# A change to a kernel

A Trainium2 kernel in raw Bass. Each change is traced through the code before it is run; then its result is given, and at the end why.

## The inputs

The reference program's inputs, by name, type and shape:

~~~text
x: float32 [8, 64, 1024]
ctx_2048: float32 [8, 1601, 1024]
mask_BxSx4224_bf0: bool [8, 64, 2112]
L0_xattn_wq: float32 [1024, 1024]
L0_xattn_wk: float32 [1024, 1024]
L0_xattn_wv: float32 [1024, 1024]
L0_xattn_wo: float32 [1024, 1024]
L0_attn_w_qkv: float32 [3072, 1024]
L0_attn_w_out: float32 [1024, 1024]
L0_ffn_Wg: float32 [8, 1024, 1024]
L0_ffn_Wu: float32 [8, 1024, 1024]
L0_ffn_Wd: float32 [8, 1024, 1024]
L0_ffn_Wr: float32 [1024, 8]
L0_ffn_temperature: float32 [1]
~~~

## The kernel

This version passes the check below. Parts that the changes do not touch are left out, as marked.

~~~python
import concourse.bass as bass
from concourse import mybir
from contextlib import ExitStack
F32 = mybir.dt.float32
F32R = mybir.dt.float32r
BF16 = mybir.dt.bfloat16
I32 = mybir.dt.int32
ALU = mybir.AluOpType
ACT = mybir.ActivationFunctionType
AX = mybir.AxisListType
P = 128
B, QL, D, KV = 8, 64, 1024, 1601
C = D // P
# ... lines 14 to 17 left out
HALF = 512
UNIT = 2048
RING = 4
AHEAD = RING - 1
MORE_RAW = 2
KFULL = 3 * HALF
KREM = KV - KFULL
KTAIL = KREM + 1
# ... lines 26 to 28 left out
FULL, KEY_LAST, VALUE_LAST, BLOCK = "full", "key_last", "value_last", "block"
def attention_units():
    blocks = iter(range(C))
    def stretch(what, b, extra):
        for u in range(7):
            yield what, b, u
            if u == (4 if what == "keys" else 2) and extra:
                yield "block", None, next(blocks)
    units = list(stretch("keys", 0, True))
    for s in range(B):
        if s + 1 < B:
            units += stretch("keys", s + 1, s < 6)
        units += stretch("values", s, s == 0)
    assert next(blocks, None) is None
    return units
ATTENTION = attention_units()
U_Q, U_K = 0, 4
U_KEYS0 = 8
U_WO = U_KEYS0 + len(ATTENTION)
LATE = 6
HALVES = {("keys", 7, 3): 0, ("keys", 7, 5): 1, ("values", 6, 0): 2, ("values", 6, 2): 3, ("values", 6, 6): 4,
          ("values", 7, 1): 5}
U_QKV = U_WO + 4
# ... lines 52 to 55 left out
W_FFN = U_FFN - U_WO + W_WO
# ... lines 57 to 77 left out
def released():
    silent, table = 0, []
    def unit(sem, value):
        nonlocal silent
        if sem is None:
# ... lines 83 to 95 left out
    for what, b, u in ATTENTION:
        if what == "block":
            unit("block_ready", u + 1)
        elif what == "keys":
# ... lines 100 to 113 left out
def landing_slots():
    slots, counts, before, used, last = [], [], [], {}, {}
    for k in range(U_FFN + NE * PER_EXPERT):
        if U_KEYS0 <= k < U_WO:
            slot = (k - U_KEYS0) % (RING + MORE_RAW)
        else:
            slot = k % RING
        before.append(last.get(slot, -1))
        last[slot] = k
# ... lines 123 to 126 left out
class Steps:
    def __init__(self, engine, sem):
        self.engine, self.sem, self.n, self.k, self.i, self.per = engine, sem, 0, 0, 0, 0
# ... lines 130 to 132 left out
    def wait(self):
        self.engine.wait_ge(self.sem, self.n + self.k + self.per * self.i)
    def loop(self, i, per):
        self.n, self.k, self.i, self.per = self.n + self.k, 0, i, per
    def end(self, turns):
        assert self.k == self.per, (self.k, self.per)
        self.n, self.k, self.i, self.per = self.n + self.per * turns, 0, 0, 0
def perceiver_block(nc, x_d, ctx_d, keys_d, tail_d, w_d, wr_d, temp_d, ident_d, rope_d, route_d, count_d, out_d):
    with ExitStack() as ctx:
        def sb(name, shape, dt=F32):
            return ctx.enter_context(nc.sbuf_tensor(name, shape, dt))
        def sem(name):
            return ctx.enter_context(nc.semaphore(name))
        new_k_d = nc.dram_tensor("new_keys_t", (B, P, C * QL), F32).ap()
        x_mid_d = nc.dram_tensor("x_mid", (P, TT * D), F32).ap()
        x_norm_d = nc.dram_tensor("x_norm", (TOK, D), F32).ap()
        ps = ctx.enter_context(nc.psum_tensor("ps", [P, 8, HALF], F32))
        raw = sb("raw", [P, RING, UNIT])
        hi = sb("hi", [P, RING, UNIT], F32R)
        lo = sb("lo", [P, RING, UNIT], F32R)
# ... lines 153 to 157 left out
        wr_hi = sb("wr_hi", [P, C, NE], F32R)
        wr_lo = sb("wr_lo", [P, C, NE], F32R)
        eps = sb("eps", [P, 1])
        stats = sb("stats", [P, TT, 2, 6])
        mv = sb("mv", [P, TT, 2])
        std = sb("std", [P, TT])
        rstd = sb("rstd", [P, TT])
        small = sb("small", [P, 15, TT * NE])
        item_w = sb("item_w", [P, TT, ITEMS])
        item_slot = sb("item_slot", [P, TT, ITEMS])
        meta = sb("meta", [P, 1 + MORE], I32)
        x = xq[:, 0:TT * D].rearrange("p (t d) -> p t d", t=TT)
        q = xq[:, :].rearrange("p (b c n) -> p b c n", b=B + 1, c=C)
        x_loaded = [sem(f"x_loaded{t}") for t in range(TT)]
        x_reloaded = sem("x_reloaded")
        x_mid_stored = sem("x_mid_stored")
        x_mid_loaded = [sem(f"x_mid_loaded{t}") for t in range(TT)]
        ident_loaded = sem("ident_loaded")
        router_loaded = sem("router_loaded")
        temp_loaded = sem("temp_loaded")
        landed = [sem(f"landed{s}") for s in range(RING + MORE_RAW)]
        new_landed = sem("new_landed")
        block_ready = sem("block_ready")
        block_copied = sem("block_copied")
        block_turned = sem("block_turned")
        new_v_copied = sem("new_v_copied")
        scaled_ready = sem("scaled_ready")
        new_p_ready = sem("new_p_ready")
        new_p_copied = sem("new_p_copied")
        early_copied = sem("early_copied")
        late_p_cleared = sem("late_p_cleared")
        late_ready = sem("late_ready")
        late_hi = sem("late_hi")
# ... lines 191 to 196 stand in the diff
        dve_step = sem("dve_step")
        eps_set = sem("eps_set")
        stats_ready = sem("stats_ready")
        std_ready = sem("std_ready")
        xn_ready = sem("xn_ready")
        ln_hi = sem("ln_hi")
        ln_turned = sem("ln_turned")
        ln_lo = sem("ln_lo")
        v_copied = sem("v_copied")
        kv_stored = [sem(f"kv_stored{s}") for s in range(2)]
        q_hi_done = sem("q_hi_done")
        q_split = sem("q_split")
        s_ready = sem("s_ready")
        lorow_ready = sem("lorow_ready")
        s_evac = sem("s_evac")
        negmax_ready = sem("negmax_ready")
        p_ready = sem("p_ready")
        pt_ready = sem("pt_ready")
        pt_hi_done = sem("pt_hi_done")
        pt_split = sem("pt_split")
        o_ready = sem("o_ready")
        rinv_ready = sem("rinv_ready")
        twice_built = sem("twice_built")
        o_norm = sem("o_norm")
        ot_ready = sem("ot_ready")
        ot_hi_done = sem("ot_hi_done")
        ot_split = sem("ot_split")
        tq_ready = sem("tq_ready")
        tq_evac = sem("tq_evac")
        hs_ready = sem("hs_ready")
        hs_used = sem("hs_used")
        hs_shifted = sem("hs_shifted")
# ... lines 229 to 270 left out
        with ExitStack() as phase:
# ... lines 272 to 276 left out
            new_v = pb("new_v", [P, TT, D])
# ... lines 278 to 291 left out
        with ExitStack() as phase:
            qk = pb("qk", [P, TT, 2 * D])
            sc = pb("head_scores", [P, 2, D])
# ... lines 295 to 302 left out
        with ExitStack() as phase:
            with ExitStack() as early:
                def eb(name, shape, dt=F32):
                    return early.enter_context(nc.sbuf_tensor(name, shape, dt))
                rows = eb("rows", [P, NT, D])
                y = eb("y", [P, NT, D])
# ... lines 309 to 318 left out
                member_b = eb("member_b", [P, TT * NE], BF16)
            pb("qk_space", [P, TT, 2 * D])
            h_hi = pb("h_hi", [P, C, H_COLS], F32R)
            h_lo = pb("h_lo", [P, C, H_COLS], F32R)
            pb("front_end", [P, 4 * D - 2 * C * H_COLS])
            count_c = pb("count_c", [P, 2 * P])
            earlier, ones = count_c[:, 0:P], count_c[:, P:2 * P]
            earlier_b, later_b, ones_b = (count_b[:, j, :] for j in range(3))
            route_c = pb("route_c", [P, ROUTE])
            places = route_c[:, 0:CAP]
            expert_ids = route_c[:, CAP:CAP + NE]
            earlier_expert = route_c[:, CAP + NE:CAP + NE + NE * NE]
            token_id, token_p, token_t = (route_c[:, CAP + NE + NE * NE + j * TT:CAP + NE + NE * NE + (j + 1) * TT]
                                          for j in range(3))
        silu = xq[:, TT * D:TT * D + 2 * CAP].rearrange("p (s n) -> p s n", s=2)
        spare = xq[:, TT * D:TT * D + 2 * TT * NE * NE].rearrange("p (s n) -> p s n", s=2)
        logits_t = xq[0:NE, TT * D:TT * D + TOK]
        xg = act_hi
        def xn_rows(n, t):
            if n == 2 and t >= 2:
                return qkt[:, :, :].rearrange("p (s c) n -> p s (c n)", s=2)[:, t - 2, :]
            return xn1[:, t, :] if n == 0 else xn2[:, t % 2, :]
        v = x
        free = released()
        release = {"gu_ready": gu_ready, "y_ready": y_ready, "out_ready": out_ready, "unit_used": unit_used,
                   "s_ready": s_ready, "o_ready": o_ready, "block_ready": block_ready}
        assert len(free) == U_FFN + NE * PER_EXPERT
        slots, counts, before = landing_slots()
        def raw_of(k):
            slot = slots[k] if k < len(slots) else k % RING
            return raw[:, slot, :] if slot < RING else raw_more[:, slot - RING, :]
        def landing(k):
            if k < len(slots):
# ... lines 352 to 364 stand in the diff
                    load(k, keys_d[b, u])
                    return
                whole = raw_of(k)[:, 0:C * (KTAIL + QL)]
                load(k, tail_d[b].rearrange("p c n -> p (c n)"), dst=whole[:, 0:C * KTAIL])
                if b == 0:
                    for j in range(2):
                        sp.wait_ge(kv_stored[j], 16 * 4)
                sp.dma_start(whole[:, C * KTAIL:], new_k_d[b]).then_inc(new_landed, 16)
            def load_values(k, b, u):
                if u < 6:
                    load(k, ctx_d[b, 2 * P * u:2 * P * (u + 1), :].rearrange("(p j) d -> p j d", j=2),
                         dst=raw_of(k).rearrange("p (j d) -> p j d", j=2))
                else:
                    load(k, ctx_d[b, KFULL:KV, :], dst=raw_of(k)[0:KREM, 0:D])
            def load_block(k, f):
                load(k, w_d[W_V + f // 2, :, (f % 2) * D:(f % 2 + 1) * D], dst=raw_of(k)[:, 0:D])
            for t in range(TT):
                sp.dma_start(x[:, t, :], x_d[t * P:(t + 1) * P, :]).then_inc(x_loaded[t], 16)
                if t == 0:
                    sp.dma_start(ident, ident_d).then_inc(ident_loaded, 16)
                if t == 1:
                    load(0, w_d[0])
            for k in range(1, RING):
                load(k, w_d[k])
            sp.dma_start(wr_raw[:, :, :], wr_d).then_inc(router_loaded, 16)
            sp.dma_start(temp, temp_d).then_inc(temp_loaded, 16)
            for k in range(RING, U_KEYS0):
                load(k, w_d[k])
            for n, (what, b, u) in enumerate(ATTENTION):
                if what == "keys":
                    load_keys(U_KEYS0 + n, b, u)
                elif what == "values":
                    load_values(U_KEYS0 + n, b, u)
                else:
                    load_block(U_KEYS0 + n, u)
            for k in range(RING):
                load(U_WO + k, w_d[W_WO + k])
            with sp.Fori(0, (U_FFN + NE * PER_EXPERT - U_WO) // RING - 1) as i:
                for k in range(RING):
                    load(U_WO + RING + k, w_d[4 * i + (W_WO + RING + k)], RING, i)
            sp.wait_ge(meta_ready, 1)
            more = sp.value_load(meta[0:1, 0:1], min_val=0, max_val=MORE)
            with sp.If(more > 0):
                with sp.Fori(0, more) as j:
                    e = sp.value_load(meta[0:1, bass.ds(j + 1, 1)], min_val=0, max_val=NE - 1)
                    for k in range(PER_EXPERT):
                        load(U_FFN + NE * PER_EXPERT + k, w_d[PER_EXPERT * e + (W_FFN + k)], PER_EXPERT, j)
            sp.wait_ge(scattered, 64 * NE + 16)
        @block.gpsimd
        def _(pool):
            for f in range(C):
# ... lines 416 to 421 stand in the diff
            pool.wait_ge(ot_split, B - LATE)
            pool.dma_start(rope_c[:, :], rope_d).then_inc(rope_loaded, 16)
            pool.wait_ge(xn_ready, 2 * TT)
            pool.dma_start(x_mid_d, xq[:, 0:TT * D]).then_inc(x_mid_stored, 16)
            pool.wait_ge(x_mid_stored, 16)
            for t in range(TT):
                pool.wait_ge(ho_ready, t + 1)
                pool.dma_start(x[:, t, :], x_mid_d[:, t * D:(t + 1) * D]).then_inc(x_mid_loaded[t], 16)
            pool.wait_ge(ho_split, TT)
            pool.dma_start(route_c[:, :], route_d).then_inc(route_loaded, 16)
            pool.dma_start(count_c[:, :], count_d).then_inc(count_loaded, 16)
            for t in range(TT):
                pool.wait_ge(xn_ready, 2 * TT + t + 1)
                pool.dma_start(x_norm_d[t * P:(t + 1) * P, :], xn_rows(2, t)).then_inc(x_norm_stored, 16)
            pool.dma_start(out_d.rearrange("(t p) d -> p t d", p=P), x[:, :, :]).then_inc(scattered, 16)
            def gather(e):
                pool.wait_ge(list_ready, e + 1)
                pool.sem_inc(pool_passed, 1)
                pool.wait_ge(x_norm_stored, 16 * TT)
                for n in range(NT):
                    pool.indirect_dma_start(rows[0:R, n, :], None, x_norm_d,
                                            bass.IndirectOffsetOnAxis(ap=source[0:R, n:n + 1], axis=0))\
                        .then_inc(gathered[n], 16)
            def scatter(e, parts=((0, 0), (0, 1), (1, 0), (1, 1))):
                for g, n in parts:
                    pool.wait_ge(y_done, 4 * e + (2 * g + n + 2))
                    pool.sem_inc(pool_passed, 1)
                    pool.wait_ge(scattered, 16)
                    pool.indirect_dma_start(out_d.rearrange("t (g d) -> (t g) d", g=2),
                                            bass.IndirectOffsetOnAxis(ap=target[0:R, g, n:n + 1], axis=0),
                                            y[0:R, n, g * HALF:(g + 1) * HALF], None, compute_op=ALU.add)\
                        .then_inc(scattered, 16)
            gather(0)
            for e in range(NE):
                if e + 1 < NE:
                    gather(e + 1)
                    scatter(e)
            scatter(NE - 1, ((0, 0), (0, 1), (1, 0)))
            pool.wait_ge(meta_ready, 1)
            more = pool.value_load(meta[0:1, 0:1], min_val=0, max_val=MORE)
            scatter(NE - 1, ((1, 1),))
            with pool.If(more > 0):
                with pool.Fori(0, more) as j:
                    gather(j + NE)
                    scatter(j + NE)
                    pool.wait_ge(scattered, 64 * j + (64 * (NE + 1) + 16))
        TURN_BANK = 2
        LIST_BANK = 5
        SUM_AT = (NCH - 8) * QL + 8
        FIRST_BANK = 7
        Y_BANK = (6, 2)
        LN_BANK = 4
        LOGITS_BANK = 3
        LOGITS_T_BANK = 2
        TQ_BANK, S_BANK, HO_BANK = 2, 6, 4
        P_BANK = (6, 6, 2, 6)
        TAIL_AT = (NCH - 1 - 8) * QL
        BLOCK_BANK, LATE_BANK, NEW_V_BANK, NEW_P_BANK = 3, 3, 4, 5
        def scores_at(j, rows):
# ... lines 481 to 513 stand in the diff
                kind = kind_of(k)
                at, value = landing(k)
                act.wait_ge(at, 16 * (per // RING) * i + value)
                if kind == KEY_LAST:
                    act.wait_ge(new_landed, 16 * (ATTENTION[k - U_KEYS0][1] + 1))
                if used:
                    act.wait_ge(*used)
                elif k >= RING:
                    name, value = free[k - RING + per]
                    grows = free[k - RING + 2 * per][1] - value
                    act.wait_ge(release[name], grows * i + (value - grows) if per else value)
                if kind == KEY_LAST:
                    (hi_a, hi_b), (raw_a, raw_b) = tail_parts(hi, k), tail_parts(raw, k)
                    act.activation(hi_a, raw_a, ACT.Copy)
                    act.activation(hi_b, raw_b, ACT.Copy).then_inc(hi_done, 1)
                    return
                act.activation(part(hi, k, kind), part(raw, k, kind), ACT.Copy).then_inc(hi_done, 1)
            def deviation(n, t):
                act.wait_ge(stats_ready, TT * n + t + 1)
                act.activation(std[:, t:t + 1], mv[:, t, 1:2], ACT.Sqrt, bias=eps[:, 0:1]).then_inc(std_ready, 1)
            def transposed_hi(n, t):
                for h in range(2):
                    j = 2 * t + h
                    act.wait_ge(ln_turned, 2 * TT * n + j + 1)
                    act.activation(act_hi[:, 4 * h:4 * h + 4, t * P:(t + 1) * P],
                                   ps[:, LN_BANK + j % 4, :].rearrange("p (c n) -> p c n", c=4),
                                   ACT.Copy).then_inc(ln_hi, 1)
            def logits_copy(t):
                act.wait_ge(logits_summed, t + 1)
                act.activation(logits_t[:, t * P:(t + 1) * P], ps[0:NE, LOGITS_T_BANK, t * P:(t + 1) * P],
                               ACT.Copy).then_inc(logits_out, 1)
            def norm(n):
                for t in range(TT):
# ... lines 547 to 572 left out
            def score_rows(s, j):
                at = j * HALF if j < 3 else KFULL - 1
                w = HALF if j < 3 else KTAIL + QL
# ... lines 576 to 580 left out
            def exps(s):
                rows = rows_of_step(s)
                act.wait_ge(negmax_ready, s + 1)
                act.activation(S[rows, :], S[rows, :], ACT.Exp, bias=nb[rows, :], scale=SCALE,
                               accum_out=sums[rows, :]).then_inc(p_ready, 1)
# ... lines 586 to 601 left out
                if s > 0:
                    act.wait_ge(ot_ready, s)
                else:
                    for j in range(2):
                        act.wait_ge(kv_stored[j], 16 * 4)
                act.activation(O[:, :], ps[:, 6:8, :].rearrange("p a n -> p (a n)"),
                               ACT.Copy, scale=rinv[:, s % 2:s % 2 + 1]).then_inc(o_norm, 1)
            def turned_copy(s):
                act.wait_ge(ot_ready, s + 1)
                view = ps[:, 6, :].rearrange("p (c n) -> p c n", c=C)
                if s < LATE:
                    act.wait_ge(q_split, s + 1)
                    act.activation(q[:, s, :, :], view, ACT.Copy).then_inc(early_copied, 1)
                else:
                    act.activation(act_hi[:, :, s * QL:(s + 1) * QL], view, ACT.Copy).then_inc(ot_hi_done, 1)
            def late(h):
                act.wait_ge(late_ready, h + 1)
                act.activation(half_tile(act_hi, h), ps[:, LATE_BANK, :].rearrange("p (c n) -> p c n", c=4),
                               ACT.Copy).then_inc(late_hi, 1)
            def block_copy(f):
                act.wait_ge(block_ready, f + 1)
                if f > 0:
                    act.wait_ge(block_turned, f)
                act.activation(block_t[:, :], ps[:, BLOCK_BANK, :], ACT.Copy).then_inc(block_copied, 1)
            def new_v_copy(f):
                act.wait_ge(block_turned, f + 1)
                act.activation(new_v[:, :, f * P:(f + 1) * P], ps[:, NEW_V_BANK, :].rearrange("p (t n) -> p t n", t=TT),
                               ACT.Copy).then_inc(new_v_copied, 1)
            def attention():
                copied = 0
                for n, (what, b, u) in enumerate(ATTENTION):
                    split(U_KEYS0 + n + AHEAD)
                    if n > 0 and ATTENTION[n - 1][0] == "block":
# ... lines 635 to 640 stand in the diff
                        if u == 3 and s >= 0:
                            weights_hi(s)
                        if u in (1, 3, 5):
                            score_rows(b, u // 2)
                        if u == 1 and s > 0:
                            turned_copy(s - 1)
                        if u == 6:
                            score_rows(b, 3)
# ... lines 649 to 655 stand in the diff
                            turned_copy(s - 1)
                            weights_hi(s)
                        if u == 1 and s + 2 < B:
                            q_hi(s + 2)
                        if u == 2 and copied < blocks_before(n):
                            new_v_copy(copied)
                            copied += 1
                        if u == 3:
                            new_weights(s)
                            if s + 1 < B:
                                exps(s + 1)
                        if u == 6:
                            attended(s)
                    before_this = HALVES.get(ATTENTION[n - 1])
                    if before_this is not None:
                        late(before_this)
                assert copied == C
            for k in range(U_Q, U_KEYS0):
                split(k + AHEAD)
                if k == U_KEYS0 - 3:
                    act.wait_ge(evacuated, O_QK + C)
                    q_hi(0)
                    q_hi(1)
            attention()
            split(U_WO + 3)
            turned_copy(B - 1)
            split(U_QKV)
            split(U_QKV + 1)
            norm(1)
            for k in range(U_QKV + 2, U_QKV + 12):
                split(k)
            def v_copy(n):
                act.wait_ge(out_ready, O_QKV + 16 + n + 1)
# ... lines 689 to 758 left out
                                   ps[:, TURN_BANK + b, 0:2 * CAP].rearrange("p (c n) -> p c n", c=2),
                                   ACT.Copy).then_inc(xg_hi, 1)
            def item(e, u0, first, more):
                if first:
                    for k in range(AHEAD):
                        split(u0 + k, PER_EXPERT, e)
                    turned_hi(e)
                for k in range(PER_EXPERT):
                    if more or k + AHEAD < PER_EXPERT:
                        split(u0 + k + AHEAD, PER_EXPERT, e, used=(gu_ready, 8 * e + 1) if k == 0 else None)
                    if k < 8:
                        act.wait_ge(gu_ready, 8 * e + (k + 1))
                        act.activation(silu[:, k % 2, :], ps[:, k % 2, 0:CAP], ACT.Silu).then_inc(silu_done, 1)
                    if k == 7 and more:
                        turned_hi(e + 1)
                    if k in (9, 11):
                        g = (k - 9) // 2
                        act.wait_ge(target_ready, e + 1)
                        for n in range(NT):
                            act.wait_ge(y_ready, 4 * e + (2 * g + n + 1))
                            act.activation(y[0:R, n, g * HALF:(g + 1) * HALF], ps[0:R, Y_BANK[g] + n, :], ACT.Copy,
                                           scale=target_w[0:R, n:n + 1]).then_inc(y_done, 1)
            turned_hi(0)
            with act.Fori(0, NE - 1) as e:
                item(e, U_FFN, False, True)
            item(NE - 1, U_FFN, False, False)
            act.wait_ge(meta_ready, 1)
            more = act.value_load(meta[0:1, 0:1], min_val=0, max_val=MORE)
            with act.If(more > 0):
                with act.Fori(0, more) as j:
                    item(j + NE, U_FFN, True, False)
        @block.vector
        def _(dve):
# ... lines 792 to 803 stand in the diff
                steps.done(dve.bn_stats(stats[:, t, h, :], x[:, t, h * HALF:(h + 1) * HALF]))
            def moments(t, first=0):
                for h in range(first, 2):
                    half_stats(t, h)
                steps.wait()
                dve.bn_aggr(mv[:, t, :], stats[:, t, :, :].rearrange("p h n -> p (h n)")).then_inc(stats_ready, 1)
            def normalise(n, t):
                dve.wait_ge(std_ready, TT * n + t + 1)
                steps.done(dve.reciprocal(rstd[:, t:t + 1], std[:, t:t + 1]))
                steps.wait()
                if t >= 2 and n == 1:
                    dve.wait_ge(ln_turned, 2 * TT * n + 2 * (t - 2) + 2)
                dve.tensor_scalar(xn_rows(n, t), x[:, t, :], mv[:, t, 0:1], rstd[:, t:t + 1],
                                  ALU.subtract, ALU.mult).then_inc(xn_ready, 1)
            def transposed_lo(n, t):
                for h in range(2):
                    j = 2 * t + h
                    to = (slice(None), slice(4 * h, 4 * h + 4), slice(t * P, (t + 1) * P))
                    dve.wait_ge(ln_hi, 2 * TT * n + j + 1)
                    dve.tensor_tensor(act_lo[to], ps[:, LN_BANK + j % 4, :].rearrange("p (c n) -> p c n", c=4),
                                      act_hi[to], ALU.subtract).then_inc(ln_lo, 1)
            dve.memset(eps[:, :], EPS).then_inc(eps_set, 1)
            for t in range(2):
                dve.wait_ge(x_loaded[t], 16)
                moments(t)
            normalise(0, 0)
            normalise(0, 1)
            split(0)
            transposed_lo(0, 0)
            transposed_lo(0, 1)
            for t in range(2, TT):
                dve.wait_ge(x_loaded[t], 16)
                moments(t)
# ... lines 837 to 843 left out
            dve.tensor_tensor(wr_lo[:, :, :], wr_raw[:, :, :], wr_hi[:, :, :], ALU.subtract).then_inc(wr_split, 1)
            def q_lo(s):
                dve.wait_ge(q_hi_done, s + 1)
                dve.tensor_tensor(qs[:, s % 2, :, QL:P], q[:, s, :, :], qs[:, s % 2, :, 0:QL],
                                  ALU.subtract).then_inc(q_split, 1)
            def score_add(s, j):
                rows = rows_of_step(s)
                w = HALF if j < 3 else KTAIL + QL
# ... lines 852 to 862 left out
            def weights_lo(s):
                for h, (a, e) in enumerate(((0, 8), (8, NCH - 1))):
                    dve.wait_ge(pt_hi_done, 2 * s + h + 1)
                    dve.tensor_tensor(pt[:, a:e, QL:P], ps[:, 4 + h, 0:(e - a) * QL].rearrange("p (k n) -> p k n", n=QL),
                                      pt[:, a:e, 0:QL], ALU.subtract).then_inc(pt_split, 1)
# ... lines 868 to 872 left out
            def turned_lo(s):
# ... lines 874 to 876 left out
                dve.tensor_tensor(act_lo[to], ps[:, 6, :].rearrange("p (c n) -> p c n", c=C), act_hi[to],
                                  ALU.subtract).then_inc(ot_split, 1)
            def late(h):
                dve.wait_ge(late_hi, h + 1)
                dve.tensor_tensor(half_tile(act_lo, h), ps[:, LATE_BANK, :].rearrange("p (c n) -> p c n", c=4),
                                  half_tile(act_hi, h), ALU.subtract).then_inc(late_split, 1)
            def attention():
                for n, (what, b, u) in enumerate(ATTENTION):
                    split(U_KEYS0 + n + AHEAD)
                    if what == "keys":
# ... lines 887 to 895 left out
                    elif what == "values":
# ... lines 897 to 904 left out
                    before_this = HALVES.get(ATTENTION[n - 1])
                    if before_this is not None:
# ... lines 907 to 913 left out
            for k in range(U_Q, U_KEYS0):
# ... lines 915 to 925 left out
                if k == U_KEYS0 - 2:
# ... lines 927 to 929 left out
            split(U_WO + 3)
# ... lines 931 to 957 left out
            def rope(g, t, i):
# ... lines 959 to 971 left out
                dve.tensor_tensor(qk[:, t, bass.ds(i * D + g * HALF, HALF)], a, b, ALU.add).then_inc(evacuated, 1)
# ... lines 973 to 980 left out
            def heads_scores(t):
# ... lines 982 to 989 left out
                dve.tensor_tensor(s3, s3, hmx.unsqueeze(2).to_broadcast([P, H, DH]),
                                  ALU.subtract).then_inc(hs_shifted, 1)
# ... lines 992 to 1000 left out
            def heads_out(t):
                dve.wait_ge(ho_hi, t + 1)
                to = [a[:, :, t * P:(t + 1) * P].rearrange("p c (b n) -> p b c n", b=2) for a in (act_lo, act_hi)]
                dve.tensor_tensor(to[0], ps[:, HO_BANK:HO_BANK + 2, :].rearrange("p b (c n) -> p b c n", c=C), to[1],
                                  ALU.subtract).then_inc(ho_split, 1)
# ... lines 1006 to 1046 left out
            dve.tensor_tensor(later_b, ones, earlier, ALU.subtract)
# ... lines 1048 to 1058 left out
            dve.scalar_tensor_tensor(out=sm(4), in0=sm(3), scalar=CENTER, in1=sm(8),
                                     op0=ALU.subtract, op1=ALU.max).then_inc(dist_ready, 1)
# ... lines 1061 to 1082 left out
            dep(dve.tensor_tensor(sm3(2), rank3, sm3(1), ALU.subtract))
# ... lines 1084 to 1106 left out
            def three_parts(items, rest):
                w = item_w[:, :, items]
                dep(dve.tensor_copy(token_w[:, :, items, 2], w))
                dep(dve.tensor_tensor(rest, w, token_w[:, :, items, 2], ALU.subtract))
                dep(dve.tensor_copy(token_w[:, :, items, 3], rest))
                dep(dve.tensor_tensor(token_w[:, :, items, 4], rest, token_w[:, :, items, 3], ALU.subtract))
# ... lines 1113 to 1125 left out
            def overflow():
# ... lines 1127 to 1137 left out
                for a in range(2):
                    steps.done(dve.tensor_scalar(over[:, a, :, :], item_slot[:, :, 0:NE], float(CAP * (a + 1)), None,
                                                 ALU.subtract))
# ... lines 1141 to 1175 left out
            def turned_lo(e):
                for b in range(4):
                    dve.wait_ge(xg_hi, 4 * e + (b + 1))
                    dve.tensor_tensor(xg[:, 2 * b:2 * b + 2, CAP:2 * CAP],
                                      ps[:, TURN_BANK + b, 0:2 * CAP].rearrange("p (c n) -> p c n", c=2),
                                      xg[:, 2 * b:2 * b + 2, 0:CAP], ALU.subtract).then_inc(xg_done, 1)
            def item(e, u0, first, more):
# ... lines 1183 to 1189 left out
                for k in range(PER_EXPERT):
                    if more or k + AHEAD < PER_EXPERT:
                        split(u0 + k + AHEAD, PER_EXPERT, e)
                    if k < 8:
                        dve.wait_ge(silu_done, 8 * e + (k + 1))
                        steps.done(dve.tensor_tensor(silu[:, k % 2, :], ps[:, k % 2, CAP:2 * CAP],
                                                     silu[:, k % 2, :], ALU.mult))
                        steps.wait()
                        steps.done(dve.tensor_copy(h_hi[:, k, 0:CAP], silu[:, k % 2, :]))
                        steps.wait()
                        dve.tensor_tensor(h_lo[:, k, 0:CAP], silu[:, k % 2, :], h_hi[:, k, 0:CAP],
                                          ALU.subtract).then_inc(h_split, 1)
                    if k == 1 and more:
                        build_list(e + 1, bass.ds(e + 1, 1))
                    if k == 3 and more:
                        take_list(e + 1)
                    if k == 7 and more:
                        turned_lo(e + 1)
                    if k == 8 and not more and not first:
                        overflow()
            turned_lo(0)
            with dve.Fori(0, NE - 1) as e:
                steps.loop(e, 22)
                item(e, U_FFN, False, True)
                steps.end(NE - 1)
            item(NE - 1, U_FFN, False, False)
            more = dve.value_load(meta[0:1, 0:1], min_val=0, max_val=MORE)
            with dve.If(more > 0):
                with dve.Fori(0, more) as j:
                    steps.loop(j, 22)
                    item(j + NE, U_FFN, True, False)
                    steps.end(0)
# ... lines 1222 to 1228 stand in the diff
                return pe.matmul(out, a_lo, b_hi, start=False, stop=last)
            def norm(n, t):
                if n == 0 and t == 0:
                    pe.wait_ge(ident_loaded, 16)
                pe.wait_ge(xn_ready, TT * n + t + 1)
                for h in range(2):
                    j = 2 * t + h
                    if j >= 4:
                        pe.wait_ge(ln_lo, 2 * TT * n + j - 3)
                    for c in range(4):
                        ins = pe.transpose(ps[:, LN_BANK + j % 4, c * P:(c + 1) * P],
                                           xn_rows(n, t)[:, (4 * h + c) * P:(4 * h + c + 1) * P], ident)
                    ins.then_inc(ln_turned, 1)
            def stationary_unit(k, out, wait, per=0, i=0):
                unit_ready(k, per, i)
                for j in range(2):
                    wait(j)
                    for c in range(C):
                        at = slice(j * D + c * P, j * D + (c + 1) * P)
                        ins = three(ps[:, out(j), :], hi[:, k % RING, at], lo[:, k % RING, at],
                                    act_hi[:, c, :], act_lo[:, c, :], c == 0, c == C - 1)
                    yield ins
            def projection(u0, base, first_bank=4, per=0, i=0, out_per=0, before=lambda half, t: None):
                for g in range(2):
                    bank = (first_bank + 4 * g) % 8
                    for half in range(2):
                        k = u0 + 2 * g + half
                        ins = None
                        unit_ready(k, per, i)
                        for t in range(TT):
                            if g == 0:
                                before(half, t)
                            if half == 0:
                                pe.wait_ge(evacuated, base + 4 * g + t - 7 + out_per * i)
                            for c in range(4):
# ... lines 1264 to 1266 left out
                                ins = three(ps[:, bank + t, :], act_hi[:, cc, rows], act_lo[:, cc, rows],
                                            hi[:, k % RING, cols], lo[:, k % RING, cols], cc == 0, cc == C - 1)
# ... lines 1269 to 1272 left out
            def chunk(u0, out, g, t, bank):
                for half in range(2):
                    k = u0 + 2 * g + half
                    unit_ready(k)
                    for c in range(4):
# ... lines 1278 to 1280 left out
                        ins = three(ps[:, bank, :], act_hi[:, cc, rows], act_lo[:, cc, rows],
                                    hi[:, k % RING, cols], lo[:, k % RING, cols], cc == 0, cc == C - 1)
                ins.then_inc(out_ready, 1)
            def half_tokens(j, h):
                cols = slice(h * TOK // 2, (h + 1) * TOK // 2)
                for c in range(C):
                    at = slice(j * D + c * P, j * D + (c + 1) * P)
                    ins = three(ps[:, j, cols], hi[:, 0, at], lo[:, 0, at], act_hi[:, c, cols], act_lo[:, c, cols],
# ... lines 1289 to 1301 left out
            for k in range(1, U_KEYS0):
# ... lines 1303 to 1307 left out
            def score_block(s, u, k):
# ... lines 1309 to 1321 left out
                w = HALF if u < 6 else KTAIL + QL
                for c in range(n):
                    cc = 4 * (u % 2) + c
                    for b, buf in enumerate((hi, lo)):
                        ins = pe.matmul(scores_at(j, slice(0, P)), qs[:, s % 2, cc, :], buf[:, k % RING, c * w:(c + 1) * w],
# ... lines 1327 to 1336 left out
            def turn_weights(s):
                pe.wait_ge(p_ready, s + 1)
                for kc in range(NCH - 1):
                    n = P if kc < 12 else KREM
# ... lines 1341 to 1383 left out
            def value_block(f, k):
# ... lines 1385 to 1389 left out
                for c in range(C):
                    at = slice(c * P, (c + 1) * P)
                    ins = three(ps[:, BLOCK_BANK, :], hi[:, k % RING, at], lo[:, k % RING, at],
# ... lines 1393 to 1403 left out
            def values(s, u, k):
# ... lines 1405 to 1415 left out
                for j in range(2 if u < 6 else 1):
                    kc = 2 * u + j
                    rows = slice(0, P if kc < 12 else KREM)
                    for h in range(2):
                        at = slice(j * D + h * HALF, j * D + (h + 1) * HALF)
                        for b, buf in enumerate((hi, lo)):
                            ins = pe.matmul(ps[:, 6 + h, :], pt[rows, kc, :], buf[rows, k % RING, at],
# ... lines 1423 to 1427 left out
            def attention():
                turned_blocks = 0
                for n, (what, b, u) in enumerate(ATTENTION):
                    k = U_KEYS0 + n
                    if what == "block":
                        value_block(u, k)
                    elif what == "keys":
# ... lines 1435 to 1445 left out
                    else:
# ... lines 1447 to 1450 left out
                        if u in (1, 6) and turned_blocks < blocks_before(n):
# ... lines 1452 to 1456 left out
                    if (what, b, u) in HALVES:
                        late(HALVES[what, b, u])
# ... lines 1459 to 1462 left out
            for t in range(TT):
# ... lines 1464 to 1467 left out
                chunk(U_WO, O_WO, 0, t, t)
            for t in range(TT):
                pe.wait_ge(evacuated, O_WO + t + 1)
                chunk(U_WO, O_WO, 1, t, t)
# ... lines 1472 to 1479 left out
            def heads_t(t):
# ... lines 1481 to 1486 left out
                for w in range(2):
                    for c in range(C):
                        ins = pe.transpose(ps[:, TQ_BANK + 2 * w + c // 4, (c % 4) * P:(c % 4 + 1) * P],
                                           qk[:, t, w * D + c * P:w * D + (c + 1) * P], ident)
# ... lines 1491 to 1642 left out
            def item(e, u0, first, more):
# ... lines 1644 to 1648 left out
                for f in range(8):
# ... lines 1650 to 1655 left out
                    for j in range(2):
                        for c in range(C):
                            if f == 0 and j == 0 and c % 2 == 0:
                                pe.wait_ge(xg_done, 4 * e + (c // 2 + 1))
                            at = slice(j * D + c * P, j * D + (c + 1) * P)
                            ins = three(ps[:, f % 2, j * CAP:(j + 1) * CAP], hi[:, k % RING, at], lo[:, k % RING, at],
# ... lines 1662 to 1668 left out
                for g in range(2):
                    for half in range(2):
# ... lines 1671 to 1678 left out
                        for n in range(NT):
                            for c in range(4):
# ... lines 1681 to 1683 left out
                                ins = three(ps[:, Y_BANK[g] + n, :], h_hi[:, cc, rows_of], h_lo[:, cc, rows_of],
                                            hi[:, k % RING, cols], lo[:, k % RING, cols], cc == 0, cc == C - 1)
# ... lines 1686 to 1702 left out
def kernel(**inputs):
# ... lines 1704 to 1707 left out
    def stationary(w):
        return w.reshape(C, P, -1, P).transpose(2, 1, 0, 3).reshape(-1, P, D)
# ... lines 1710 to 1714 left out
    qkv = g["L0_attn_w_qkv"].reshape(4, 3, D // 4, D)
# ... lines 1716 to 1718 left out
    units += [moving(qkv[:, n].reshape(D, D).T) for n in (0, 2, 1)]
# ... lines 1720 to 1725 left out
    in_pairs = context[:, :KFULL].reshape(B, 6, P, 2, D).transpose(0, 1, 3, 2, 4).reshape(B, KFULL, D)
    keys = in_pairs.reshape(B, 3, HALF, 2, 4, P).transpose(0, 1, 3, 5, 4, 2).reshape(B, 6, P, UNIT)
    tail = context[:, KFULL - 1:].reshape(B, KTAIL, C, P).transpose(0, 3, 2, 1)
# ... lines 1729 to 1746 left out
    arrays = {
        "x_in": g["x"].reshape(TOK, D),
        "context": context,
        "keys": keys,
# ... lines 1751 to 1761 left out
    args = [nc.dram_tensor(k, v.shape, F32, kind="ExternalInput").ap() for k, v in arrays.items()]
    out = nc.dram_tensor("out", (TOK, D), F32, kind="ExternalOutput").ap()
    perceiver_block(nc, *args, out)
    r = _run(nc, [arrays], core_ids=[0])
    return r.results[0]["out"].reshape(B, QL, D)
~~~

## The check

Each version is built for the chip and then run in the instruction-level simulator with its race detector on. The run must end, and the outputs must be finite and agree with the reference within bounds. A version can fail by a data race, a semaphore race, a deadlock, NaN or inf, wrong values, a read of memory that it has not written, or a refusal by the build. The simulator fills memory that was never written with NaN and refuses most reads of bytes that still belong to an earlier tile. The race detector takes semaphore waits and drains, with what follows from them, as order. Queue order serves between TensorE's matmuls and transposes, except in the row-tile case below; on another engine it does not order a compute instruction's write after an earlier compute instruction's read, whatever the distance. It also counts as data races, when nothing orders them, two engines on one PSUM bank and 32-partition quadrant, reads included; two matmuls from different row tiles of one tiling mode into one bank and quadrant; and two Pool instructions in which different Q7 cores both read or both write the same 16 partitions, the cores being counted from each operand's start partition. A wait on an engine's compute instruction covers its earlier compute instructions. Most reads of SBUF or PSUM bytes last written under another tensor's name are refused, padding included.

## Change 1, to the kernel above

~~~diff
--- before.py
+++ after.py
@@ -191,6 +191,7 @@
         late_split = sem("late_split")
         hi_done = sem("hi_done")
         lo_done = sem("lo_done")
+        tail_lo = sem("tail_lo")
         unit_used = sem("unit_used")
         out_ready = sem("out_ready")
         evacuated = sem("evacuated")
@@ -352,13 +353,45 @@
                 return landed[slots[k]], 16 * counts[k]
             u = k - PER_EXPERT
             return landed[slots[u]], 16 * (counts[u] + PER_EXPERT // RING)
+        def part(buf, k, kind):
+            whole = raw_of(k) if buf is raw else buf[:, k % RING, :]
+            if kind == KEY_LAST:
+                return whole[:, 0:C * (KTAIL + QL)]
+            if kind == VALUE_LAST:
+                return whole[0:KREM, 0:D]
+            if kind == BLOCK:
+                return whole[:, 0:D]
+            return whole
+        def half_tile(buf, h):
+            return buf[:, 4 * (h % 2):4 * (h % 2) + 4, (h // 2) * P:(h // 2 + 1) * P]
+        def blocks_before(n):
+            return sum(what == "block" for what, _, _ in ATTENTION[:n])
+        def tail_parts(buf, k):
+            whole = part(buf, k, KEY_LAST)
+            if buf is raw:
+                return (whole[:, 0:C * KTAIL].rearrange("p (c n) -> p c n", c=C),
+                        whole[:, C * KTAIL:].rearrange("p (c n) -> p c n", c=C))
+            by_chunk = whole.rearrange("p (c n) -> p c n", c=C)
+            return by_chunk[:, :, 0:KTAIL], by_chunk[:, :, KTAIL:]
+        def tails_before(k):
+            return sum(kind_of(m) in (KEY_LAST, VALUE_LAST) for m in range(U_KEYS0, min(k, U_WO)))
+        def kind_of(k):
+            if not U_KEYS0 <= k < U_WO:
+                return FULL
+            what, b, u = ATTENTION[k - U_KEYS0]
+            if what == "block":
+                return BLOCK
+            return FULL if u < 6 else (KEY_LAST if what == "keys" else VALUE_LAST)
         block = ctx.enter_context(nc.Block())
         @block.sync
         def _(sp):
             def load(k, src, per=0, i=0, dst=None):
                 last = before[k] if k < len(slots) else k - RING
                 if last >= 0:
-                    sp.wait_ge(lo_done, last + 1 + per * i)
+                    if kind_of(last) in (KEY_LAST, VALUE_LAST):
+                        sp.wait_ge(tail_lo, tails_before(last + 1))
+                    else:
+                        sp.wait_ge(lo_done, last + 1 - tails_before(last) + per * i)
                 sp.dma_start(raw_of(k) if dst is None else dst, src).then_inc(landing(k)[0], 16)
             def load_keys(k, b, u):
                 if u < 6:
@@ -416,6 +449,19 @@
                 pool.wait_ge(evacuated, O_QK + C + f + 1)
                 pool.dma_start(new_k_d[:, :, f * QL:(f + 1) * QL].rearrange("b p n -> p b n"),
                                kvs[:, f % 2, :].rearrange("p (b n) -> p b n", b=B)).then_inc(kv_stored[f % 2], 16)
+            for n in range(len(ATTENTION)):
+                k = U_KEYS0 + n
+                kind = kind_of(k)
+                if kind not in (KEY_LAST, VALUE_LAST):
+                    continue
+                pool.wait_ge(hi_done, k + 1)
+                if kind == KEY_LAST:
+                    (lo_a, lo_b), (raw_a, raw_b), (hi_a, hi_b) = (tail_parts(a, k) for a in (lo, raw, hi))
+                    pool.tensor_tensor(lo_a, raw_a, hi_a, ALU.subtract)
+                    pool.tensor_tensor(lo_b, raw_b, hi_b, ALU.subtract).then_inc(tail_lo, 1)
+                else:
+                    pool.tensor_tensor(part(lo, k, kind), part(raw, k, kind), part(hi, k, kind),
+                                       ALU.subtract).then_inc(tail_lo, 1)
             pool.wait_ge(q_split, B)
             pool.wait_ge(o_ready, B)
             pool.dma_start(x[:, :, :], x_d.rearrange("(t p) d -> p t d", p=P)).then_inc(x_reloaded, 16)
@@ -481,33 +527,6 @@
             return ps[rows, j, 0:HALF] if j < 3 else ps[rows, 5, TAIL_AT:TAIL_AT + KTAIL + QL]
         def rows_of_step(s):
             return slice(QL * (s % 2), QL * (s % 2 + 1))
-        def part(buf, k, kind):
-            whole = raw_of(k) if buf is raw else buf[:, k % RING, :]
-            if kind == KEY_LAST:
-                return whole[:, 0:C * (KTAIL + QL)]
-            if kind == VALUE_LAST:
-                return whole[0:KREM, 0:D]
-            if kind == BLOCK:
-                return whole[:, 0:D]
-            return whole
-        def half_tile(buf, h):
-            return buf[:, 4 * (h % 2):4 * (h % 2) + 4, (h // 2) * P:(h // 2 + 1) * P]
-        def blocks_before(n):
-            return sum(what == "block" for what, _, _ in ATTENTION[:n])
-        def tail_parts(buf, k):
-            whole = part(buf, k, KEY_LAST)
-            if buf is raw:
-                return (whole[:, 0:C * KTAIL].rearrange("p (c n) -> p c n", c=C),
-                        whole[:, C * KTAIL:].rearrange("p (c n) -> p c n", c=C))
-            by_chunk = whole.rearrange("p (c n) -> p c n", c=C)
-            return by_chunk[:, :, 0:KTAIL], by_chunk[:, :, KTAIL:]
-        def kind_of(k):
-            if not U_KEYS0 <= k < U_WO:
-                return FULL
-            what, b, u = ATTENTION[k - U_KEYS0]
-            if what == "block":
-                return BLOCK
-            return FULL if u < 6 else (KEY_LAST if what == "keys" else VALUE_LAST)
         @block.scalar
         def _(act):
             def split(k, per=0, i=0, used=None):
@@ -635,6 +654,8 @@
                         block_copy(ATTENTION[n - 1][2])
                     if what == "keys":
                         s = b - 1
+                        if u == 0 and s == 0:
+                            exps(0)
                         if u == 0 and copied < blocks_before(n):
                             new_v_copy(copied)
                             copied += 1
@@ -649,7 +670,6 @@
                             if b == 0:
                                 new_v_copy(copied)
                                 copied += 1
-                                exps(0)
                     elif what == "values":
                         s = b
                         if u == 0 and s == B - 1:
@@ -792,12 +812,9 @@
             steps = Steps(dve, dve_step)
             def split(k, per=0, i=0):
                 kind = kind_of(k)
+                if kind in (KEY_LAST, VALUE_LAST):
+                    return
                 dve.wait_ge(hi_done, k + 1 + per * i)
-                if kind == KEY_LAST:
-                    (lo_a, lo_b), (raw_a, raw_b), (hi_a, hi_b) = (tail_parts(a, k) for a in (lo, raw, hi))
-                    dve.tensor_tensor(lo_a, raw_a, hi_a, ALU.subtract)
-                    dve.tensor_tensor(lo_b, raw_b, hi_b, ALU.subtract).then_inc(lo_done, 1)
-                    return
                 dve.tensor_tensor(part(lo, k, kind), part(raw, k, kind), part(hi, k, kind),
                                   ALU.subtract).then_inc(lo_done, 1)
             def half_stats(t, h):
@@ -1222,7 +1239,10 @@
         @block.tensor
         def _(pe):
             def unit_ready(k, per=0, i=0):
-                pe.wait_ge(lo_done, k + 1 + per * i)
+                if kind_of(k) in (KEY_LAST, VALUE_LAST):
+                    pe.wait_ge(tail_lo, tails_before(k + 1))
+                else:
+                    pe.wait_ge(lo_done, k + 1 - tails_before(k) + per * i)
             def three(out, a_hi, a_lo, b_hi, b_lo, first, last):
                 pe.matmul(out, a_hi, b_hi, start=first, stop=False)
                 pe.matmul(out, a_hi, b_lo, start=False, stop=False)
~~~

### Trace

1. The hunks, in order.
- New semaphore `tail_lo`.
- `part`, `half_tile`, `blocks_before`, `tail_parts`, `kind_of` move above the block; `tails_before` is new.
- SP `load` waits on `tail_lo` for a tail unit, otherwise on `lo_done` less the tails.
- Pool gains a loop of subtracts from `raw` and `hi` into `lo`, which increment `tail_lo`.
- The old helper copies are removed.
- ACT `exps(0)` moves from keys 0, u=6 to keys 1, u=0.
- DVE `split` returns at once for tails.
- PE `unit_ready` chooses its semaphore in the same way as SP.

2. Do the counts agree? Keys 0 takes n=0..7 (block at n=5, tail at n=7), so units 8..15 with the tail at 15. Keys 1 also has a block, with its tail at n=15, unit 23. Values 0 starts at n=16 (unit 24): u=0,1,2, block at n=19, then u=3..6, tail at n=23, unit 31.
- Unit 14: `lo_done >= 14 + 1 - 0` = 15, and DVE has done units 0..14, which is 15 increments.
- Unit 15: `tails_before(16)` = 1, Pool's first increment.
- Unit 16: 16 + 1 - 1 = 16 increments, units 0..14 and 16. Exact.
- Unit 24: 25 - 2 = 23, since 15 and 23 are absent. Exact.
- Last unit, values 7 u=6, `U_WO-1`: `tails_before(U_WO)` = 16, and there are 8 key and 8 value tails.
- Units from `U_WO` on: `min(k, U_WO)` fixes the subtraction at 16, and `per * i` grows as before, because the dynamic loops hold no tails.

3. Can SP overwrite a raw slot that Pool still reads? Unit 15 lies in slot (15-8)%6 = 1. The next user of slot 1 is unit 21, with `before[21]` = 15, so SP waits `tail_lo >= 1`. Unit 16 is in slot 2; unit 22 waits for 16. At the handover, `load(U_WO + k)` takes `before`, the last true user of that slot, and picks the semaphore by its kind. For `k >= len(slots)` the last unit is `k - RING`, which is FULL. ACT's read of raw is covered too, since both low-part producers wait for `hi_done`.

4. Is the new write of `lo` ordered after PE's reads of the old unit? Pool waits `hi_done, k + 1`. For unit 15, ACT waits for the release of unit 11, by PE, before it writes `hi` slot 3 and increments. Pool therefore inherits that order for `lo` slot 3. DVE's write of unit 11 into `lo` preceded PE's use of it. The next writer of slot 3 is unit 19: DVE waits `hi_done >= 20`, ACT had waited for the release of 15, and PE had waited `tail_lo >= 1` before its reads. The same chain protects `hi` slot 3 from ACT while Pool reads it. Value tails use this chain with rows 0:65 only.

5. Are two subtracts and one increment enough for keys? `lo_a` covers columns 0:66 of each chunk and `lo_b` columns 66:130; 8 × 130 = 1040 of 2048 elements. They are disjoint, and neither reads what the other writes. The Trainium skill's GPSIMD reference warns that consecutive Pool instructions are no barrier between Q7 cores. Every operand here starts at partition 0, so each core keeps its own 16 partitions, and a wait on the second instruction covers the first. Nothing on the Pool queue consumes `lo`.

6. Are the operands legal? All three are SBUF tensors, and no PSUM operand appears. The key-tail views have three dimensions and the value-tail views two, with unit inner step, at 4-byte elements. 65 partitions from 0 need no special start. DVE computed the same F32R output from the same inputs, and the elementwise path on Pool computes in fp32. Low parts keep their values.

7. Who writes the bytes first? ACT waits `landed` and, for KEY_LAST, `new_landed` at 16*(b+1); Pool reads after `hi_done`, hence after both DMAs. Can the next `new_landed` DMA be in flight by then? Unit 23's load comes after SP's wait for `before[23]` = 17, `lo_done` of unit 17, which implies `hi_done >= 18`, so ACT has passed its wait for unit 15. The semaphore stays unambiguous.

8. Can Pool's queue position deadlock? Ahead of the loop stand the eight `kv_stored` DMAs, waiting for `evacuated` from the projection stage. SP already waits for both counts of 64 before it loads unit 15's new keys, so Pool has issued them. Behind the loop stands the x reload, which waits `o_ready, B`; that needs PE through values 7, and so all 16 tails. The loop delays nothing that attention needs. ACT's `split(18)` runs at n=7 and needs unit 14's release; no cycle arises.

9. The moved `exps(0)`: at n=8 ACT first runs `split(U_KEYS0 + 11)` = unit 19, needing unit 15's release. PE gives it after the tail scores, waiting on `tail_lo` and not on `p_ready` for step 0 in that unit. Then ACT waits `negmax_ready >= 1`. The DVE lines that produce it are left out, but the wait itself is unchanged. At n=7 `new_v_copy` raises `copied` to 1 and `blocks_before(8)` = 1, so no copy is due at n=8 and the new order swaps nothing there. `exps(0)` still precedes `score_rows(1, 0)` at u=1, `weights_hi(0)` at u=3, and `exps(1)` in values 0. `S` rows 0:64 are next written by step 2, much later. A PE wait for `p_ready` in keys 1, u=0 would come after unit 15's release, so ACT could still reach `exps(0)`.

10. Which orders vanish with the DVE subtracts? DVE no longer waits `hi_done` for a tail three units ahead, and PE no longer learns DVE progress from `lo_done` at a tail. At unit 15, the old `lo_done >= 16` meant DVE had reached `split` in iteration n=4; unit 14's wait already gives n=3. Does the tail score write in bank 5, columns 256:386, need that step? The other bank-5 reader shown in the attention stage is `weights_lo`, whose reads come with u≥3 because `weights_hi` runs there. The old wait reached only the start of that iteration, so it could not have covered them; another wait had to. Lines 1309 to 1321, which would hold it, are left out. For DVE, the printed consumers carry `pt_hi_done`, `q_hi_done` and `late_hi` of their own. The omitted DVE lines remain a residual risk.

11. Later aliases: may the attention phase's buffers be reused while Pool reads `raw_more`? PE waits `tail_lo >= 16` before the last values unit, and every later `out_ready` follows it, so writers released by PE inherit the order. The helper names are bound before `block.sync` runs, and `raw_of` stands above `part`.

12. Weighing. No fault follows from the printed lines. The riskiest new access is Pool's write of `lo` while PE consumes the ring; `pool.wait_ge(hi_done, k + 1)`, together with ACT's release wait, closes it. The remaining doubt is an order that some omitted line took from DVE's removed waits, which would show as a data race. The forecast is a pass.

Verdict before the run: it passes the check (chance of passing: 77 in 100).

### Result

The version passed the check. It also gave the right result on a Trainium2 chip.

## Why change 1 passed

A near version failed with a semaphore race:

~~~text
SemaphoreRace: DVE (I-2331) increments semaphore 133:lo_done from 15 to 16 and is not ordered after SP (I-93)'s wait for it >= 13, which can be met by DVE (I-2322) (incremented it to 13) and also by this update: on hardware the wait may pass after either.
~~~

From that version to this one:

~~~diff
--- before.py
+++ after.py
@@ -375,5 +375,5 @@
             return by_chunk[:, :, 0:KTAIL], by_chunk[:, :, KTAIL:]
         def tails_before(k):
-            return sum(kind_of(m) in (KEY_LAST, VALUE_LAST) for m in range(U_KEYS0, k))
+            return sum(kind_of(m) in (KEY_LAST, VALUE_LAST) for m in range(U_KEYS0, min(k, U_WO)))
         def kind_of(k):
             if not U_KEYS0 <= k < U_WO:
@@ -389,7 +389,8 @@
                 last = before[k] if k < len(slots) else k - RING
                 if last >= 0:
-                    if not per and kind_of(last) in (KEY_LAST, VALUE_LAST):
+                    if kind_of(last) in (KEY_LAST, VALUE_LAST):
                         sp.wait_ge(tail_lo, tails_before(last + 1))
-                    sp.wait_ge(lo_done, last + 1 + per * i)
+                    else:
+                        sp.wait_ge(lo_done, last + 1 - tails_before(last) + per * i)
                 sp.dma_start(raw_of(k) if dst is None else dst, src).then_inc(landing(k)[0], 16)
             def load_keys(k, b, u):
@@ -813,5 +814,4 @@
                 kind = kind_of(k)
                 if kind in (KEY_LAST, VALUE_LAST):
-                    dve.sem_inc(lo_done, 1)
                     return
                 dve.wait_ge(hi_done, k + 1 + per * i)
@@ -1242,5 +1242,6 @@
                 if kind_of(k) in (KEY_LAST, VALUE_LAST):
                     pe.wait_ge(tail_lo, tails_before(k + 1))
-                pe.wait_ge(lo_done, k + 1 + per * i)
+                else:
+                    pe.wait_ge(lo_done, k + 1 - tails_before(k) + per * i)
             def three(out, a_hi, a_lo, b_hi, b_lo, first, last):
                 pe.matmul(out, a_hi, b_hi, start=first, stop=False)
~~~

The easiest place to break was the count on `lo_done`, once the tail units left DVE. DVE's `split` now executes a bare `return` for a tail, so every `lo_done` increment in `split` rides on a subtract. The waiters make up the gap with `last + 1 - tails_before(last)` on SP and `k + 1 - tails_before(k)` on PE, and wait on `tail_lo` for the tails.

The near version kept the old numbers with `dve.sem_inc(lo_done, 1)`. Its message fits unit 15, the first tail: I-2331 takes `lo_done` from 15 to 16. SP's wait for 13 is `last + 1` with last = 12, before unit 18 reloads raw slot 4. I-2322, likely unit 12's subtract, should meet it. The bare increment is tied to no subtract's completion, so it could supply the thirteenth count while unit 12 is still being read.

The message fits the rule that an increment which could meet a wait in place of one that it counted must be ordered after that wait or after the increments that it counted. The Trainium skill's PSUM page supports the mechanism: for a sequencer instruction such as a nop, the sequencer waits only until earlier instructions are dispatched, so an increment on it is no completion signal, while an update attached to the producing engine instruction fires on completion. With the bare increment gone, wait 13 on SP is met by unit 12's subtract.

The trace in hindsight. The forecast was right. Step 2 decided it: its counts 15, 16, 23 and 16 hold on recount. It did not ask whether each increment marks completion, which was the near version's fault.

Step 10 is false in three places. "columns 256:386": `range(NCH - 1)` must reach kc = 12, so NCH is 14 and the columns are 320:450. "reads come with u≥3": for step 7 `weights_hi` runs at values u=0. "could not have covered them": unit 23's split runs at n=12, after `weights_hi(0)` at n=11, so the old wait may well have covered `weights_lo(0)`.

Step 9's `p_ready` placement and step 10's closing rest on left-out lines. The pass settles, in the simulator, that another order covers bank 5, and that the moved `exps(0)` does not deadlock.

To carry over. When some units of a counted stream move to another engine, recount every wait on the old semaphore, and check that no skipped unit is filled in with a bare `sem_inc`, which marks no engine completion, unless it is ordered after the wait that it could meet or after the increments which that wait counts. Also list the buffers and banks that the old wait ordered as a side effect.
